# Row-sum split, reduction and normalisation steps of both attentions moved to a per-step plan with a configurable lag, plus new offsets for the statistics and shift inserts

A Trainium2 kernel in raw Bass for eight cores, reviewed for correctness before it was run.

## The reference

~~~python
import numpy as np
import jax
import jax.numpy as jnp
def _softmax(x, axis=-1):
    return jax.nn.softmax(x, axis=axis)
def _gelu(x):
    return jax.nn.gelu(x, approximate=True)
def _silu(x):
    return jax.nn.silu(x)
def _sigmoid(x):
    return jax.nn.sigmoid(x)
def _layernorm(x, axis=-1, eps=1e-5):
    m = jnp.mean(x, axis=axis, keepdims=True)
    v = jnp.var(x, axis=axis, keepdims=True)
    return (x - m) / jnp.sqrt(v + eps)
def _scatter_add(tgt, idx, src, axis=0):
    return tgt.at[idx].add(src)
def _segment_sum(src, seg, n):
    return jax.ops.segment_sum(src, seg, n)
kernel_name = 'mk_seq_postln_d1_jaxref_2048_37e4fd'
def setup_inputs(seed: int = 0):
    np.random.seed(seed)
    _w = jnp.asarray
    def _L0_attn_setup():
        import jax, jax.numpy as jnp
        import numpy as np
        D_MODEL = 2048
        HEADS = 16
        HEAD_DIM = D_MODEL // HEADS
        key = jax.random.key(seed)
        k1, k2, k3 = jax.random.split(key, 3)
        B, S = (1, 2048)
        x = jax.random.normal(k1, (B, S, D_MODEL), dtype=jnp.float32)
        Wqkv_w = jax.random.normal(k2, (D_MODEL + 2 * HEAD_DIM, D_MODEL), dtype=jnp.float32) * D_MODEL ** (-0.5)
        Wqkv_b = jnp.zeros((D_MODEL + 2 * HEAD_DIM,), dtype=jnp.float32)
        out_w = jax.random.normal(k3, (D_MODEL, D_MODEL), dtype=jnp.float32) * D_MODEL ** (-0.5)
        out_b = jnp.zeros((D_MODEL,), dtype=jnp.float32)
        return {'x': x, 'Wqkv_w': Wqkv_w, 'Wqkv_b': Wqkv_b, 'out_w': out_w, 'out_b': out_b}
    _L0_attn_in = _L0_attn_setup()
    def _L0_ffn_setup():
        import jax, jax.numpy as jnp
        import numpy as np
        N_HEAD = 16
        N_EMBD = 2048
        R = 8
        HEAD_DIM = N_EMBD // N_HEAD
        D_STD = HEAD_DIM - R
        THRESHOLD = 0.1
        B, T = (4, 1024)
        key = jax.random.key(seed)
        k1, k2, k3, k4, k5 = jax.random.split(key, 5)
        fused_dim = 2 * N_HEAD * D_STD + N_EMBD + 2 * N_HEAD * R
        x = jax.random.normal(k1, (B, T, N_EMBD), dtype=jnp.float32)
        Wa = jax.random.normal(k2, (N_EMBD, fused_dim), dtype=jnp.float32) * 0.02
        Wp = jax.random.normal(k3, (N_EMBD, N_EMBD), dtype=jnp.float32) * 0.02
        w_std = jax.random.uniform(k4, (N_HEAD,), dtype=jnp.float32, minval=0.3, maxval=0.7)
        w_rec = jax.random.uniform(k5, (N_HEAD,), dtype=jnp.float32)
        return {'x': x, 'Wa': Wa, 'Wp': Wp, 'w_std': w_std, 'w_rec': w_rec}
    _L0_ffn_in = _L0_ffn_setup()
    _d = {
        "L0_attn_x": _L0_attn_in["x"],
        "L0_attn_Wqkv_w": _L0_attn_in["Wqkv_w"],
        "L0_attn_Wqkv_b": _L0_attn_in["Wqkv_b"],
        "L0_attn_out_w": _L0_attn_in["out_w"],
        "L0_attn_out_b": _L0_attn_in["out_b"],
        "L0_ffn_Wa": _L0_ffn_in["Wa"],
        "L0_ffn_Wp": _L0_ffn_in["Wp"],
        "L0_ffn_w_std": _L0_ffn_in["w_std"],
        "L0_ffn_w_rec": _L0_ffn_in["w_rec"],
    }
    _x0 = _d["L0_attn_x"]
    _d["L0_attn_x"] = jax.random.normal(jax.random.fold_in(jax.random.key(seed), 1), (8, 2048, 2048), dtype=_x0.dtype)
    del _x0
    return _d
def reference(L0_attn_x, L0_attn_Wqkv_w, L0_attn_Wqkv_b, L0_attn_out_w, L0_attn_out_b, L0_ffn_Wa, L0_ffn_Wp, L0_ffn_w_std, L0_ffn_w_rec):
    def _L0_attn_ref(x, Wqkv_w, Wqkv_b, out_w, out_b):
        import jax, jax.numpy as jnp
        import numpy as np
        D_MODEL = 2048
        HEADS = 16
        HEAD_DIM = D_MODEL // HEADS
        B, S, _ = x.shape
        qkv = jnp.einsum('bsd,ed->bse', x, Wqkv_w) + Wqkv_b
        q = qkv[..., :D_MODEL]
        k = qkv[..., D_MODEL:D_MODEL + HEAD_DIM]
        v = qkv[..., D_MODEL + HEAD_DIM:]
        q = q.reshape(B, S, HEADS, HEAD_DIM)
        scale = 1.0 / np.sqrt(HEAD_DIM)
        scores = jnp.einsum('bqhd,bkd->bhqk', q, k) * scale
        min_val = jnp.finfo(scores.dtype).min
        causal = jnp.tril(jnp.ones((S, S), dtype=bool))
        scores = jnp.where(causal[None, None], scores, min_val)
        attn = jax.nn.softmax(scores, axis=-1)
        ctx = jnp.einsum('bhqk,bkd->bqhd', attn, v)
        ctx = ctx.reshape(B, S, D_MODEL)
        out = jnp.einsum('bsd,ed->bse', ctx, out_w) + out_b
        return out
    def _L0_ffn_ref(x, Wa, Wp, w_std, w_rec):
        import jax, jax.numpy as jnp
        import numpy as np
        N_HEAD = 16
        N_EMBD = 2048
        R = 8
        HEAD_DIM = N_EMBD // N_HEAD
        D_STD = HEAD_DIM - R
        THRESHOLD = 0.1
        B, T = (4, 1024)
        Bx, Tx, C = x.shape
        H, D, Ds, r = (N_HEAD, HEAD_DIM, D_STD, R)
        s_std = jnp.sqrt(jnp.clip(w_std, 1e-08, None))
        s_rec = jnp.sqrt(jnp.clip(w_rec, 1e-08, None))
        col_scale = jnp.concatenate([jnp.repeat(s_std, Ds), jnp.repeat(s_std, Ds), jnp.ones((C,), dtype=x.dtype), jnp.repeat(s_rec, r), jnp.repeat(s_rec, r)])
        Wb = Wa * col_scale[None, :]
        fused = x @ Wb
        q_std_end = H * Ds
        k_std_end = q_std_end + H * Ds
        v_end = k_std_end + C
        q_low_end = v_end + H * r
        def heads(t, d):
            return t.reshape(Bx, Tx, H, d).transpose(0, 2, 1, 3)
        Q_std = heads(fused[..., :q_std_end], Ds)
        K_std = heads(fused[..., q_std_end:k_std_end], Ds)
        V = heads(fused[..., k_std_end:v_end], D)
        Q_low = heads(fused[..., v_end:q_low_end], r)
        K_low = heads(fused[..., q_low_end:], r)
        use_ra = (w_rec > THRESHOLD)[None, :, None, None]
        q_tail = jnp.where(use_ra, K_low, Q_low)
        k_tail = jnp.where(use_ra, Q_low, K_low)
        Qf = jnp.concatenate([Q_std, q_tail], axis=-1)
        Kf = jnp.concatenate([K_std, k_tail], axis=-1)
        scale = 1.0 / jnp.sqrt(jnp.asarray(D, dtype=x.dtype))
        scores = jnp.einsum('bhtd,bhsd->bhts', Qf, Kf) * scale
        causal = jnp.tril(jnp.ones((Tx, Tx), dtype=bool))
        scores = jnp.where(causal[None, None], scores, jnp.finfo(scores.dtype).min)
        attn = jax.nn.softmax(scores, axis=-1)
        out = jnp.einsum('bhts,bhsd->bhtd', attn, V)
        y = out.transpose(0, 2, 1, 3).reshape(Bx, Tx, C)
        return y @ Wp
    x = L0_attn_x
    x = _layernorm(x + _L0_attn_ref(x, L0_attn_Wqkv_w, L0_attn_Wqkv_b, L0_attn_out_w, L0_attn_out_b), axis=-1)
    x = _layernorm(x + _L0_ffn_ref(x, L0_ffn_Wa, L0_ffn_Wp, L0_ffn_w_std, L0_ffn_w_rec), axis=-1)
    return x
~~~

## The kernel before

This version passed the check below.

Parts that the change does not touch are left out, as marked.

~~~python
import math
import contextlib
from collections import deque
import numpy as np
import concourse.bass as bass
import concourse.mybir as mybir
from concourse.bass_utils import run_bass_kernel_spmd
F32 = mybir.dt.float32
BF16 = mybir.dt.bfloat16
AF = mybir.ActivationFunctionType
ALU = mybir.AluOpType
AX = mybir.AxisListType
S = 2048
D = 2048
H = 16
NCH = D // 128
NJ = S // 128
NW = S // 512
ISQ = 1.0 / math.sqrt(128.0)
EPS = 1e-5
ENGINES = ("tensor", "vector", "scalar", "gpsimd", "sync")
CONST0 = 16928
# ... lines 23 to 27 left out
class Prog:
# ... lines 29 to 53 left out
    def pe(self, fn, waits=(), inc=True):
        return self.do("tensor", fn, waits=waits, inc="mm" if inc else None)
    def ve(self, fn, waits=()):
        return self.do("vector", fn, waits=waits, inc="ve")
# ... lines 58 to 65 left out
    def emit(self):
        nc = self.nc
        with contextlib.ExitStack() as es:
            handles = {n: es.enter_context(nc.semaphore(n)) for n in self.counts}
            with nc.Block() as block:
                for eng_name in ENGINES:
# ... lines 72 to 74 left out
                    def body(eng, items=items):
                        waited = {}
                        for fn, waits, inc, inc_by in items:
                            for (sname, val) in waits:
                                if waited.get(sname, 0) < val:
                                    eng.wait_ge(handles[sname], val)
                                    waited[sname] = val
# ... lines 82 to 93 left out
STEPS = head_steps()
NST = len(STEPS)
WIN_END = [max(i for i, s in enumerate(STEPS) if s[0] == w) for w in range(NW)]
WIN_BEG = [min(i for i, s in enumerate(STEPS) if s[0] == w) for w in range(NW)]
# ... lines 98 to 103 left out
def build_program():
    nc = bass.Bass("TRN2", target_bir_lowering=False)
    x_d = nc.dram_tensor("x", [S, D], F32, kind="ExternalInput")
    xT_d = nc.dram_tensor("xT", [NW, 128, NCH, 512], F32, kind="ExternalInput")
    wq_d = nc.dram_tensor("wq", [18, 128, NCH * 128], F32, kind="ExternalInput")
    bqk_d = nc.dram_tensor("bqk", [128, 18], F32, kind="ExternalInput")
    bv_d = nc.dram_tensor("bv", [128, 128], F32, kind="ExternalInput")
    wo_d = nc.dram_tensor("wo", [4, H, 128, 512], F32, kind="ExternalInput")
    bo_d = nc.dram_tensor("bo", [128, D], F32, kind="ExternalInput")
    wqk_d = nc.dram_tensor("wqk", [H, 2, 128, NCH * 128], F32, kind="ExternalInput")
    wv_d = nc.dram_tensor("wv", [H // 2, 128, NCH * 256], F32, kind="ExternalInput")
    wp_d = nc.dram_tensor("wp", [4, H, 128, 512], F32, kind="ExternalInput")
    csel_d = nc.dram_tensor("csel", [128, H], F32, kind="ExternalInput")
    wrec_d = nc.dram_tensor("wrecb", [128, H], F32, kind="ExternalInput")
    out_d = nc.dram_tensor("out", [S, D], F32, kind="ExternalOutput")
    x2_d = nc.dram_tensor("x2_res", [S, D], F32, kind="Internal")
    rr_d = nc.dram_tensor("rr_res", [2 * H, NW, 512], F32, kind="Internal")
    P = Prog(nc)
# ... lines 122 to 144 left out
    mbias = [const(f"mbias{i}", [128, 1], F32) for i in range(2)]
    lsum = [const(f"lsum{i}", [128, 1], F32) for i in range(2)]
    lsq = [const(f"lsq{i}", [128, 1], F32) for i in range(2)]
    lnm = [const(f"lnm{i}", [128, 1], F32) for i in range(2)]
# ... lines 149 to 165 left out
    hi1 = row("hi1", 36864, 512, BF16)
    lo1 = row("lo1", 37888, 512, BF16)
    cf1 = [row(f"cf1_{i}", 38912 + 2048 * i, 512, F32) for i in range(5)]
    cf1.append(row("cf1_5", 55296, 512, F32))
    rb1 = [row(f"rb1_{i}", 49152 + 2048 * i, 512, F32) for i in range(2)]
    r41 = row("r41", 53248, 512, F32)
    zs = [row(f"z{i}", 8192 * i, D, F32) for i in range(4)]
    x2bf = [row(f"x2bf{i}", 32768 + 4096 * i, D, BF16) for i in range(2)]
# ... lines 174 to 178 left out
    pt2 = [row(f"pt2_{i}", 28672 + 2048 * i, 1024, BF16) for i in range(4)]
    acc2 = row("acc2", 36864, 1024, F32)
    hi2 = row("hi2", 40960, 512, BF16)
    lo2 = row("lo2", 41984, 512, BF16)
    cf2 = [row(f"cf2_{i}", 43008 + 2048 * i, 512, F32) for i in range(5)]
    rb2 = [row("rb2", 53248, 512, F32)]
    r42 = row("r42", 55296, 512, F32)
    root = contextlib.ExitStack()
    def ps(name, cols):
        return root.enter_context(nc.psum_tensor(name, [128, cols], F32))
# ... lines 189 to 229 left out
    tok_strip = P.ve(lambda v: v.memset(strip[:, 96:128], 1.0), waits=[t0])
    tok_bqs = P.ve(lambda v: v.tensor_scalar_mul(bqs[:, :], bqk[:, 0:H], ISQ), waits=tok_small)
    t0 = P.ve(lambda v: v.tensor_scalar_max(csel[:, :], csel[:, :], 1e-8), waits=[tok_cs])
    tok_m01 = P.ve(lambda v: v.tensor_single_scalar(m01[:, :], wrecb[:, :], 0.1, ALU.is_gt),
                   waits=[tok_wr])
    tok_ck = P.ac(lambda s: s.activation(colk[:, :], csel[:, :], AF.Sqrt), waits=[t0])
    tok_cq = P.ac(lambda s: s.mul(colq[:, :], colk[:, :], ISQ), waits=[tok_ck])
    def gen_proj(lhs, rhs, waits_of, evac, free_after=None):
        b = next_pj()
        tok = None
        for c in range(NCH):
            wt = waits_of(c)
            if c == 0:
                wt = wt + [pj_free[b]]
            tok = P.pe(lambda t, c=c, b=b: t.matmul(pj[b][:, :], lhs(c), rhs(c),
                                                    start=(c == 0), stop=(c == NCH - 1)),
                       waits=wt, inc=(c == NCH - 1))
            if c == NCH - 1:
                pj_free[b] = evac(pj[b], tok)
                if free_after is not None:
                    free_after(tok)
            yield 1.0
    def run(gen):
        for _ in gen:
            pass
    class Att:
        def __init__(self, tag, row0, kbuf, qbuf, vbuf, ctx, pt, acc, hi, lo, cf, rb, r4,
                     bc_at, norm_at, bc_at_last, norm_at_last, rb_last,
                     cf_last):
            self.tag, self.row0 = tag, row0
            self.bc_at, self.norm_at, self.norm_at_last = bc_at, norm_at, norm_at_last
            self.bc_at_last = bc_at_last
            self.rb_last, self.cf_last = rb_last + [r4], cf_last
            self.rb_last_free, self.cf_last_free = [], []
            self.kbuf, self.qbuf, self.vbuf, self.ctx = kbuf, qbuf, vbuf, ctx
            self.pt, self.acc, self.hi, self.lo = pt, acc, hi, lo
            self.cf, self.rb, self.r4 = cf, rb, r4
            self.k_ok, self.q_ok, self.v_ok = {}, {}, {}
            self.s_done = {}
            self.pv_done = {}
            self.mb_ok, self.mh_ok = {}, {}
            self.s_tok = {}
            self.exp_tok = {}
            self.p_ok = {}
            self.pt_pe = [None] * 4
            self.pt_ve = [None] * 4
            self.c_free = None
            self.cf_ok = {}
            self.cf_free = [None] * len(cf)
            self.hl_src_read = None
            self.hl_free = None
            self.hi_ok = None
            self.lo_ok = None
            self.fold_ok = None
            self.l_tok = {}
            self.r_tok, self.ro_tok = {}, {}
# ... lines 286 to 294 left out
        def feed(self, target):
            while self.used < target:
                cost = next(self.stream, None) if self.stream is not None else None
                if cost is None:
                    self.stream = None
                    cost = target - self.used
                self.used += cost
                while self.inserts and self.inserts[0][0] <= self.used:
                    self.inserts.popleft()[1]()
        def insert(self, after, fn):
            self.inserts.append((self.used + after, fn))
            self.inserts = deque(sorted(self.inserts, key=lambda e: e[0]))
        def stats(self, h):
            b = pj_turn[0] % 2
            q, k = self.qbuf(h), self.kbuf(h)
            e = h % 2
            tm = P.pe(lambda t: t.matmul(pj[b][:, 0:S // 8], q[:, 0:S:16], k[:, 0:S:8],
                                         start=True, stop=True),
                      waits=[self.q_ok[(h, w)] for w in range(NW)] +
                            [self.k_ok[(h, w)] for w in range(NW)] + [pj_free[b]])
            self.mh_ok[h] = P.ve(lambda v: v.reduce_max(mhat[e][:, :], pj[b][:, 0:S // 8],
                                                        axis=AX.X), waits=[tm])
            pj_free[b] = self.mh_ok[h]
        def shift(self, h):
            if h in self.mb_ok:
                return
# ... lines 321 to 325 left out
            self.mb_ok[h] = P.ve(lambda v: v.reduce_max(mbias[e][:, :], pj[b][:, 0:128],
                                                        axis=AX.X, negate=True),
                                 waits=[tm, self.exp_tok.get((h - 1) * NST - 1)])
            pj_free[b] = self.mb_ok[h]
        def scores(self, g):
            h, i = g // NST, g % NST
            w, kind, chunk = STEPS[i]
            if i == 0:
                self.shift(h)
            sp = s_ps[g % 2]
            q, k = self.qbuf(h), self.kbuf(h)
            pcs = pieces(w, kind, chunk)
            def mm(t):
                last = None
                for (c, q0, o, n) in pcs:
                    last = t.matmul(sp[:, o:o + n], k[:, c * 128:(c + 1) * 128],
                                    q[:, w * 512 + q0:w * 512 + q0 + n], start=True, stop=True)
                return last
            self.s_tok[g] = P.pe(mm, waits=[self.q_ok[(h, w)], self.k_ok[(h, chunk // 4)],
                                            self.exp_tok.get(g - 2)] +
                                 ([bank_free[2 + 2 * (g % 2)], bank_free[3 + 2 * (g % 2)]]
                                  if g < 2 else []))
            if i in WIN_END:
                self.s_done[(h, w)] = self.s_tok[g]
            n = pcs[-1][2] + pcs[-1][3]
            b = g % 4
            pt = self.pt[b]
            self.exp_tok[g] = P.ac(lambda s: s.activation(pt[:, 0:n], sp[:, 0:n], AF.Exp,
                                                          bias=mbias[h % 2][:, :]),
                                   waits=[self.s_tok[g], self.mb_ok[h], self.pt_pe[b],
                                          self.pt_ve[b]] + (self.first_pt if g < 4 else []))
            ok = self.exp_tok[g]
            if kind != "full":
# ... lines 359 to 365 left out
        def sums(self, g):
            h, i = g // NST, g % NST
            w, kind, chunk = STEPS[i]
            acc = self.acc
# ... lines 370 to 372 left out
            if w == 0:
                if kind == "a":
                    t1 = P.ve(lambda v: v.tensor_copy(acc[:, 512:1024], pt[:, 0:512]),
                              waits=[ok, self.hl_src_read, self.fold_ok])
                    t = P.ve(lambda v: v.tensor_add(acc[:, 640:1024], acc[:, 640:1024],
                                                    pt[:, 512:896]), waits=[t1])
                else:
                    t1 = P.ve(lambda v: v.tensor_add(acc[:, 768:1024], acc[:, 768:1024],
                                                     pt[:, 0:256]), waits=[ok, self.acc_ok])
# ... lines 382 to 386 left out
            elif i == first + 1:
                p0, b0 = self.first_tile
                if kind == "full":
                    t = P.ve(lambda v: v.tensor_add(acc[:, :], p0[:, :], pt[:, :]),
                             waits=[ok, self.p_ok[g - 1], self.hl_src_read])
                else:
                    raise AssertionError
                self.pt_ve[b0] = t
# ... lines 395 to 397 left out
            elif kind == "a":
                P.ve(lambda v: v.tensor_add(acc[:, 0:512], acc[:, 0:512], pt[:, 0:512]),
                     waits=[ok, self.acc_ok])
                t = P.ve(lambda v: v.tensor_add(acc[:, 640:1024], acc[:, 640:1024],
                                                pt[:, 512:896]))
            else:
                P.ve(lambda v: v.tensor_add(acc[:, 256:512], acc[:, 256:512], pt[:, 0:256]),
                     waits=[ok, self.acc_ok])
# ... lines 406 to 408 left out
            self.pt_ve[g % 4] = t
            if i == WIN_END[w]:
                if w > 0:
                    t = P.ve(lambda v: v.tensor_add(acc[:, 0:512], acc[:, 0:512],
                                                    acc[:, 512:1024]), waits=[t])
                self.fold_ok = t
        def split_hi(self, w):
            src = self.acc[:, 512:1024] if w == 0 else self.acc[:, 0:512]
            self.hi_ok = P.ac(lambda s: s.copy(self.hi[:, :], src),
                              waits=[self.fold_ok, self.hl_free])
        def split_lo(self, w):
            src = self.acc[:, 512:1024] if w == 0 else self.acc[:, 0:512]
            self.lo_ok = P.ve(lambda v: v.tensor_sub(self.lo[:, :], src, self.hi[:, :]),
                              waits=[self.hi_ok, self.fold_ok, self.hl_free])
            self.hl_src_read = self.lo_ok
        def lsum(self, h, w):
            band = strip[:, 96 - 32 * w:224 - 32 * w]
            end = NW - 1 if h < H - 1 else NW - 2
            def mm(t):
                t.matmul(l_ps[:, :], band, self.hi[:, :], start=(w == 0), stop=False)
                return t.matmul(l_ps[:, :], band, self.lo[:, :], start=False, stop=(w == end))
            self.l_tok[h] = P.pe(mm, waits=[self.hi_ok, self.lo_ok, tok_strip] +
                                 ([self.r_tok.get(h - 1), bank_free[7]] if w == 0 else []))
            self.hl_free = self.l_tok[h]
        def recip(self, h):
            n = 128 if h < H - 1 else 96
            self.r_tok[h] = P.ve(lambda v: v.reciprocal(self.r4[0:n, :], l_ps[0:n, :]),
                                 waits=[self.l_tok[h], self.ro_tok.get(h - 1)])
            self.ro_tok[h] = P.dma("sync", f"{self.tag}ro", rr_d[self.row0 + h, 0:n // 32, :],
                                   self.r4[0:n:32, :], waits=[self.r_tok[h]])
        def rbuf(self, h, w):
            if h == H - 1:
                return self.rb_last[w], None
            n = (h * NW + w) % len(self.rb)
            return self.rb[n], n
        def cbuf(self, h, w):
            if h == H - 1 and self.cf_last[w] is not None:
                return self.cf_last[w], None
            n = (h * NW + w) % len(self.cf)
            return self.cf[n], n
        def bcast(self, h, w):
            rb, n = self.rbuf(h, w)
            free = self.rb_free[n] if n is not None else self.rb_last_free
            self.rb_ok[(h, w)] = P.dma("sync", f"{self.tag}bc{w}", rb[:, :],
                                       rr_d[self.row0 + h, w:w + 1, :].broadcast_to([128, 512]),
                                       waits=[self.ro_tok[h], free])
        def norm(self, h, w):
            rb, n = self.rbuf(h, w)
            cf, m = self.cbuf(h, w)
            t = P.ve(lambda v: v.tensor_mul(self.ctx[:, h * S + w * 512:h * S + (w + 1) * 512],
                                            cf[:, :], rb[:, :]),
                     waits=[self.rb_ok[(h, w)], self.cf_ok[(h, w)]] + self.ctx_guard)
            if n is not None:
                self.rb_free[n] = t
            if m is not None:
                self.cf_free[m] = t
            self.norm_tok[(h, w)] = t
        def tail(self):
            h, w = H - 1, NW - 1
            ones = strip[:, 96:97].broadcast_to([128, 128])
            def mm(t):
                t.matmul(l_ps[:, :], ones, self.hi[:, :], start=True, stop=False)
                return t.matmul(l_ps[:, :], ones, self.lo[:, :], start=False, stop=True)
            t = P.pe(mm, waits=[self.hi_ok, self.lo_ok, self.r_tok[h]])
            for i in range(NW - 1):
                self.norm(h, i)
            self.rb_ok[(h, w)] = P.ve(lambda v: v.reciprocal(self.r4[:, :], l_ps[:, :]),
                                      waits=[t, self.ro_tok[h]])
            self.norm(h, w)
        def values(self, g):
            h, i = g // NST, g % NST
            w, kind, chunk = STEPS[i]
            pt = self.pt[g % 4]
            pcs = pieces(w, kind, chunk)
            beg, end = i == WIN_BEG[w], i == WIN_END[w]
            def mm(t):
                last = None
                for n_, (c, q0, o, n) in enumerate(pcs):
                    last = t.matmul(c_ps[:, q0:q0 + n], self.vbuf(h)[:, c * 128:(c + 1) * 128],
                                    pt[:, o:o + n], start=(beg and n_ == 0),
                                    stop=(end and n_ == 1))
                return last
            t = P.pe(mm, waits=[self.p_ok[g], self.v_ok[(h, chunk)], self.v_ok[(h, chunk + 1)]] +
                     ([self.c_free, bank_free[6]] if beg else []))
            self.pt_pe[g % 4] = t
            self.pv_done[h] = t
            if end:
                cf, m = self.cbuf(h, w)
                self.c_free = P.ac(lambda s: s.copy(cf[:, :], c_ps[:, :]),
                                   waits=[t, self.cf_free[m] if m is not None else
                                          self.cf_last_free])
                self.cf_ok[(h, w)] = self.c_free
        L_AT = {4: 0, 6: 1, 12: 2}
        def side(self, g):
            h, i = g // NST, g % NST
            if i in WIN_END:
                self.split_lo(WIN_END.index(i))
            if h > 0:
                norm_at = self.norm_at if h < H - 1 else self.norm_at_last
                bc_at = self.bc_at if h < H - 1 else self.bc_at_last
                if i == 1:
                    self.recip(h - 1)
                if i in norm_at:
                    self.norm(h - 1, norm_at[i])
                if i in bc_at:
                    self.bcast(h - 1, bc_at[i])
            if h == H - 1:
                if i == 14:
                    self.recip(h)
                    for w in range(NW - 1):
                        self.bcast(h, w)
        def run(self, target):
            n = H * NST
            self.scores(0)
            for g in range(n):
                h, i = g // NST, g % NST
                if g + 1 < n:
                    self.scores(g + 1)
                if i in WIN_END:
                    self.split_hi(WIN_END.index(i))
                self.side(g)
                self.feed(target(h, i))
                self.values(g)
                if i in self.L_AT:
                    self.lsum(h, self.L_AT[i])
                if i == 0 and h > 0:
                    self.lsum(h - 1, 3)
    at1 = Att("a1", 0, lambda h: kT, lambda h: q1[h % 2], lambda h: v1, bufA, pt1, acc1, hi1,
              lo1, cf1, rb1, r41, {3: 0, 4: 1, 6: 2, 7: 3}, {6: 0, 7: 1, 9: 2, 10: 3},
              {3: 0, 4: 1, 7: 2, 9: 3}, {6: 0, 8: 1, 10: 2, 12: 3},
              [row(f"rl1_{i}", 24576 + 2048 * i, 512, F32) for i in range(3)], [None] * NW)
    def xt(c, w):
        return bufB[:, c * S + w * 512:c * S + (w + 1) * 512]
    def load_ws(n, src, tok_free):
        ws_tok[n % 3] = P.dma("gpsimd", f"ws{n % 3}", ws[n % 3][:, :], src, waits=[tok_free])
    wo_tok, wp_tok = [], []
    def load_big(buf, src, tok_free):
        return [P.dma("gpsimd", f"big{ew}",
                      buf[:, ew * H * 512:(ew + 1) * H * 512].rearrange("p (h e) -> p h e", h=H),
                      src[ew, :, :, :].rearrange("h p e -> p h e"), waits=[tok_free])
                for ew in range(4)]
    def q1_group(h, w):
        wt = ws[h % 3]
        lw = ws_tok[h % 3]
        def evac(b, tok):
            at1.q_ok[(h, w)] = P.ac(lambda s: s.activation(
                q1[h % 2][:, w * 512:(w + 1) * 512], b[:, :], AF.Identity,
                bias=bqs[:, h:h + 1], scale=ISQ),
                waits=[tok, tok_bqs, at1.s_done.get((h - 2, w))])
            return at1.q_ok[(h, w)]
        def after(tok):
            if w == NW - 1 and h + 3 < H:
                load_ws(h + 3, wq_d[h + 3, :, :], tok)
            if w == NW - 1 and h == H - 1:
                wo_tok.extend(load_big(bufB, wo_d, tok))
                load_ws(0, wqk_d[0, 0, :, :], tok)
                load_ws(1, wqk_d[0, 1, :, :], tok)
# ... lines 566 to 568 left out
    def k1_group(w):
        def evac(b, tok):
            t = P.ac(lambda s: s.activation(kT[:, w * 512:(w + 1) * 512], b[:, :], AF.Identity,
                                            bias=bqk[:, 16:17]), waits=[tok] + tok_small)
            for h in range(H):
                at1.k_ok[(h, w)] = t
            return t
        return gen_proj(lambda c: wk1[:, c * 128:(c + 1) * 128], lambda c: xt(c, w),
                        lambda c: [tok_wk, tok_x[(w, c)]], evac)
    def v1_group(w):
        b = next_pj()
        t = None
        for j in range(4):
            def mm(te, j=j):
                last = None
                for c in range(NCH):
                    s0 = c * S + w * 512 + j * 128
                    last = te.matmul(pj[b][:, j * 128:(j + 1) * 128], bufB[:, s0:s0 + 128],
                                     wv1[:, c * 128:(c + 1) * 128],
                                     start=(c == 0), stop=(c == NCH - 1))
                return last
            t = P.pe(mm, waits=[tok_wv, tok_x[(w, NCH - 1)], pj_free[b]])
        o = 4 * w * 128
        t = P.ve(lambda v: v.tensor_add(
            v1[:, o:o + 512].rearrange("p (j f) -> p j f", j=4),
            pj[b][:, :].rearrange("p (j f) -> p j f", j=4),
            bv[:, :].unsqueeze(1).broadcast_to([128, 4, 128])), waits=[t] + tok_small)
        for j in range(4):
            for h in range(H):
                at1.v_ok[(h, 4 * w + j)] = t
        pj_free[b] = t
    kv_end = [None]
    for w in range(NW):
        run(k1_group(w))
        v1_group(w)
        run(q1_group(0, w))
    kv_end[0] = P.tok("mm")
    at1.stats(0)
    run(q1_group(1, 0))
    at1.shift(0)
    run(q1_group(1, 1))
    at1.used = 32.0
    def stream1():
        for h in range(1, H):
            for w in range(2 if h == 1 else 0, NW):
                for u in q1_group(h, w):
                    yield u
                if w == NW - 1:
                    at1.insert(7.0, lambda h=h: at1.stats(h))
                    at1.insert(11.5, lambda h=h: at1.shift(h))
                    yield 0.0
    at1.stream = stream1()
    LEAD1 = 36.0
    def target1(h, i):
        return 64.0 * h + LEAD1 + 64.0 * (i + 1) / NST
    ztok = [None] * 4
    tok_bo = P.dma("sync", "bo", bo[:, :], bo_d[:, :], waits=[kv_end[0], at1.v_ok[(0, NJ - 1)]])
    at1.run(target1)
    def outproj(att, ctx, wbuf, w_tok, resid, first_z, zfree, bias_tok, finish, hooks):
        turn = [0]
        state = {"zrel": [None] * 4, "sq": None}
        def next_bank():
            b = turn[0] % 8
            turn[0] += 1
            return b
        def heads(b, j, ew, hs, waits, inc):
            def mm(t):
                last = None
                for h in hs:
                    last = t.matmul(banks[b], ctx[:, h * S + j * 128:h * S + (j + 1) * 128],
                                    wbuf[:, (ew * H + h) * 512:(ew * H + h + 1) * 512],
                                    start=(h == 0), stop=(h == H - 1))
                return last
            return P.pe(mm, waits=waits, inc=inc)
        def load_z(j, waits):
            ztok[j % 4] = P.dma("sync", f"zl{j % 4}", zs[j % 4][:, :],
                                resid[j * 128:(j + 1) * 128, :], waits=waits)
        def add_bias(j):
            if bias_tok is not None:
                z = zs[j % 4]
                ztok[j % 4] = P.gp(lambda g: g.tensor_add(z[:, :], z[:, :], bo[:, :]),
# ... lines 650 to 666 left out
        def layernorm(j):
            e = j % 2
            z = zs[j % 4]
            cs, cq = cols(j)
            a = P.ve(lambda v: v.reduce_sum(lsum[e][:, :], cs[:, :], axis=AX.X),
                     waits=[state[("stt", j)]])
            a = P.ve(lambda v: v.tensor_scalar_mul(lnm[e][:, :], lsum[e][:, :], -1.0 / D),
                     waits=[a])
            a = P.ve(lambda v: v.tensor_scalar(lms[e][:, :], lnm[e][:, :], lnm[e][:, :], EPS,
# ... lines 676 to 686 left out
        for ew in range(4):
            bs = [next_bank() for _ in range(4)]
            if ew == 0:
                for j in range(4):
                    heads(bs[j], j, 0, range(H - 1),
                          [att.norm_tok[(H - 2, NW - 1)], w_tok[0], bank_free[bs[j]]], False)
                    if j == 0:
                        att.tail()
                        for jj in first_z:
                            load_z(jj, zfree + [att.norm_tok[(H - 1, NW - 2)]])
                        bank_free[7] = att.rb_ok[(H - 1, NW - 1)]
                        for jj in range(4):
                            add_bias(jj)
                ts = [heads(bs[j], j, 0, [H - 1], [att.norm_tok[(H - 1, NW - 1)]], True)
                      for j in range(4)]
                for j in range(4):
                    evict(bs[j], j, 0, ts[j])
            else:
                for j in range(4):
                    t = heads(bs[j], j, ew, range(H), [w_tok[ew], bank_free[bs[j]]], True)
# ... lines 707 to 729 left out
    zsq4 = [const(f"zq4_{i}", [128, 4], F32) for i in range(4)]
    n1 = H * NST
    for i in (0, 1):
        bank_free[i] = pj_free[i]
        bank_free[2 + i] = at1.exp_tok[n1 - 2]
        bank_free[4 + i] = at1.exp_tok[n1 - 1]
    bank_free[6] = at1.c_free
    def slot(h, which):
        return (2 * h + which) % 3
    blend_ok = {}
    def blend(h):
        qt = ws[slot(h, 0)][:, :].rearrange("p (c e) -> p c e", c=NCH)[:, :, 120:128]
        kt = ws[slot(h, 1)][:, :].rearrange("p (c e) -> p c e", c=NCH)[:, :, 120:128]
        lt = ltmp[:, :].rearrange("p (c e) -> p c e", c=NCH)
        a = P.ve(lambda v: v.tensor_sub(lt, kt, qt),
                 waits=[ws_tok[slot(h, 0)], ws_tok[slot(h, 1)], tok_m01, blend_ok.get(h - 1)])
        a = P.ve(lambda v: v.tensor_scalar_mul(lt, lt, m01[:, h:h + 1]), waits=[a])
        P.ve(lambda v: v.tensor_add(qt, qt, lt), waits=[a])
        blend_ok[h] = P.ve(lambda v: v.tensor_sub(kt, kt, lt), waits=[a])
    x2t_ok = [None] * NJ
    st1 = {"bf": [None, None], "tp": [None, None]}
    def finish1(j, z, tok):
        jb = j % 2
        tok_store = P.dma("sync", f"st{j % 4}", x2_d[j * 128:(j + 1) * 128, :], z[:, :],
                          waits=[tok])
        tok_bf = P.ac(lambda s: s.copy(x2bf[jb][:, :], z[:, :]),
                      waits=[tok, st1["tp"][jb]])
        st1["tp"][jb] = P.dma(
            "sync", f"tp{jb}",
            bufA[:, :].rearrange("p (c s) -> p c s", c=NCH)[:, :, j * 128:(j + 1) * 128],
            x2bf[jb][:, :].rearrange("p (c f) -> p c f", c=NCH),
            waits=[tok_bf], transpose=True)
        x2t_ok[j] = st1["tp"][jb]
        return [tok_store, tok_bf]
    zrel1, c1_end = outproj(at1, bufA, bufB, wo_tok, x_d, range(4),
                            [at1.pv_done[H - 1], at1.acc_ok], tok_bo, finish1,
                            {8: lambda: blend(0)})
    tok_wv2 = [P.dma("gpsimd", "lwk", wv2[:, :], wv_d[0, :, :], waits=[P.tok("gp")])]
    at2 = Att("a2", H, lambda h: k2[h % 2], lambda h: q2[h % 2], lambda h: v2[h % 3], bufB, pt2,
              acc2, hi2, lo2, cf2, rb2, r42, {3: 0, 5: 1, 7: 2, 9: 3}, {5: 0, 7: 1, 9: 2, 11: 3},
              {3: 0, 6: 1, 8: 2, 10: 3}, {6: 0, 8: 1, 10: 2, 12: 3},
              [row(f"rl2_{i}", 2048 * i, 512, F32) for i in range(3)],
              [None, row("cl2", 12288, 512, F32), None, None])
    at2.ctx_guard = [c1_end]
    at2.first_pt = zrel1[0] + zrel1[1] + zrel1[2] + zrel1[3]
    pj_free[0], pj_free[1] = bank_free[0], bank_free[1]
    def x2_waits(w):
        return [x2t_ok[4 * w + j] for j in range(4)]
    zguard = {("q", 0): zrel1[0], ("k", 0): zrel1[0], ("k", 1): zrel1[2], ("q", 1): zrel1[3]}
    vguard = [zrel1[1], zrel1[1] + zrel1[2], zrel1[2]]
    def qk2_group(h, w, kind):
        which = 0 if kind == "q" else 1
        wt = ws[slot(h, which)]
        buf = (q2 if kind == "q" else k2)[h % 2]
        col = (colq if kind == "q" else colk)
        def evac(b, tok):
            prev = at2.s_done.get((h - 2, w if kind == "q" else NW - 1))
            t = P.ac(lambda s: s.activation(buf[:, w * 512:(w + 1) * 512], b[:, :], AF.Copy,
                                            scale=col[:, h:h + 1]),
                     waits=[tok, tok_cq, prev] + zguard[(kind, h % 2)])
            (at2.q_ok if kind == "q" else at2.k_ok)[(h, w)] = t
            return t
        def after(tok):
            if w == NW - 1:
                n = 2 * h + which + 3
                if n < 2 * H:
                    load_ws(n, wqk_d[n // 2, n % 2, :, :], tok)
                    if n % 2 == 1:
                        at2.insert(42.0, lambda: blend(n // 2))
                if h == H - 1 and kind == "k":
                    wp_tok.extend(load_big(bufA, wp_d, tok))
        return gen_proj(lambda c: wt[:, c * 128:(c + 1) * 128],
                        lambda c: bufA[:, c * S + w * 512:c * S + (w + 1) * 512],
                        lambda c: [blend_ok[h]] + x2_waits(w), evac, after)
    def v2_pair(g, t0):
        b = next_pj()
        tok = None
        for n in range(2 * NCH):
            tt, c = n // NCH, n % NCH
            s0 = c * S + (t0 + tt) * 128
            wt = [tok_wv2[0], x2t_ok[t0 + tt]] + ([pj_free[b]] if n == 0 else [])
            tok = P.pe(lambda t, tt=tt, c=c, s0=s0: t.matmul(
                pj[b][:, tt * 256:(tt + 1) * 256], bufA[:, s0:s0 + 128],
                wv2[:, c * 256:(c + 1) * 256], start=(c == 0), stop=(c == NCH - 1)),
                waits=wt, inc=(n == 2 * NCH - 1))
            if n == 2 * NCH - 1:
                for i in range(2):
# ... lines 817 to 819 left out
                    te = P.ve(lambda v, src=src, dst=dst: v.tensor_copy(dst, src),
                              waits=[tok, at2.pv_done.get(h - 3)] + vguard[h % 3])
                    at2.v_ok[(h, t0)] = te
                    at2.v_ok[(h, t0 + 1)] = te
                pj_free[b] = te
                if t0 == NJ - 2 and g + 1 < H // 2:
                    tok_wv2[0] = P.dma("gpsimd", "lwk", wv2[:, :], wv_d[g + 1, :, :], waits=[tok])
            yield 0.5
    for w in range(3):
        run(qk2_group(0, w, "q"))
    for w in range(3):
        run(qk2_group(0, w, "k"))
    for t in range(0, 12, 2):
        run(v2_pair(0, t))
    run(qk2_group(0, 3, "q"))
    run(qk2_group(0, 3, "k"))
    at2.inserts.clear()
    at2.stats(0)
    run(v2_pair(0, 12))
    at2.shift(0)
    run(v2_pair(0, 14))
    blend(1)
    def stream2():
        for h in range(1, H):
            for kind in ("q", "k"):
                for w in range(NW):
                    for u in qk2_group(h, w, kind):
                        yield u
            at2.insert(7.0, lambda h=h: at2.stats(h))
            at2.insert(11.5, lambda h=h: at2.shift(h))
            if h % 2 == 0:
                for t in range(0, NJ, 2):
                    for u in v2_pair(h // 2, t):
                        yield u
    at2.stream = stream2()
    def begin2(h):
        return 384.0 * (h // 2) + (128.0 if h % 2 else 0.0)
    def lead2(h):
        return 36.0 if h % 2 else 0.0
    def target2(h, i):
        a = begin2(h) + lead2(h)
        b = begin2(h + 1) + lead2(h + 1)
        return a + (b - a) * (i + 1) / NST
    at2.run(target2)
    for i in (0, 1):
        bank_free[i] = pj_free[i]
        bank_free[2 + i] = at2.exp_tok[n1 - 2]
        bank_free[4 + i] = at2.exp_tok[n1 - 1]
    bank_free[6] = at2.c_free
    ztok[0] = ztok[1] = ztok[2] = ztok[3] = None
    stored = [None] * 4
    def finish2(j, z, tok):
        stored[j % 4] = P.dma("sync", f"st{j % 4}", out_d[j * 128:(j + 1) * 128, :], z[:, :],
                              waits=[tok])
        return [stored[j % 4]]
    outproj(at2, bufB, bufA, wp_tok, x2_d, range(4),
            [at2.pv_done[H - 1], at2.acc_ok], None, finish2, {})
    P.do("sync", lambda e: None, waits=stored)
    P.do("gpsimd", lambda e: None, waits=stored)
# ... lines 879 to 881 left out
_NC_CACHE = None
def kernel(L0_attn_x, L0_attn_Wqkv_w, L0_attn_Wqkv_b, L0_attn_out_w, L0_attn_out_b,
           L0_ffn_Wa, L0_ffn_Wp, L0_ffn_w_std, L0_ffn_w_rec):
    global _NC_CACHE
    if _NC_CACHE is None:
        _NC_CACHE = build_program()
# ... lines 888 to 905 left out
    for h in range(H):
        q = np.concatenate([wa[:, h * 120:(h + 1) * 120],
                            wa[:, 5888 + h * 8:5888 + (h + 1) * 8]], axis=1)
        k = np.concatenate([wa[:, nstd + h * 120:nstd + (h + 1) * 120],
                            wa[:, 6016 + h * 8:6016 + (h + 1) * 8]], axis=1)
        heads.append(np.stack([chunked(q), chunked(k)]))
    base = {
        "wq": np.stack([chunked(wqT[:, e * 128:(e + 1) * 128]) for e in range(18)]),
# ... lines 914 to 927 left out
    for b in range(8):
        m = dict(base)
        m["x"] = np.ascontiguousarray(x[b])
        m["xT"] = np.ascontiguousarray(
            x[b].T.reshape(NCH, 128, NW, 512).transpose(2, 1, 0, 3))
        in_maps.append(m)
    res = run_bass_kernel_spmd(nc, in_maps, core_ids=list(range(8)))
    out = np.stack([res.results[b]["out"] for b in range(8)], axis=0).astype(np.float32)
    return out
~~~

## The change

The change replaces the hard-wired `side` and `L_AT` schedule with a `plan()` table, so each attention can choose when its row-sum split, the ones-matmul, the broadcasts and the normalisations are issued. The first attention, and the last head of the second, delay the split by one step. The ScalarE copy `split_hi` then sits behind one more exponential instead of stalling on the VectorE fold. Broadcasts and normalisations of the first attention are spread wider, and the shift reduction is issued later after its statistics matmul.

~~~diff
--- before.py
+++ after.py
@@ -253,10 +253,11 @@
         for _ in gen:
             pass
     class Att:
         def __init__(self, tag, row0, kbuf, qbuf, vbuf, ctx, pt, acc, hi, lo, cf, rb, r4,
-                     bc_at, norm_at, bc_at_last, norm_at_last, rb_last,
-                     cf_last):
+                     lag, lag_last, l_at, bc_at, norm_at, bc_at_last,
+                     norm_at_last, rb_last, cf_last):
+            self.lag, self.lag_last, self.l_at = lag, lag_last, l_at
             self.tag, self.row0 = tag, row0
             self.bc_at, self.norm_at, self.norm_at_last = bc_at, norm_at, norm_at_last
             self.bc_at_last = bc_at_last
             self.rb_last, self.cf_last = rb_last + [r4], cf_last
@@ -497,46 +498,75 @@
                 self.c_free = P.ac(lambda s: s.copy(cf[:, :], c_ps[:, :]),
                                    waits=[t, self.cf_free[m] if m is not None else
                                           self.cf_last_free])
                 self.cf_ok[(h, w)] = self.c_free
-        L_AT = {4: 0, 6: 1, 12: 2}
-        def side(self, g):
-            h, i = g // NST, g % NST
-            if i in WIN_END:
-                self.split_lo(WIN_END.index(i))
-            if h > 0:
-                norm_at = self.norm_at if h < H - 1 else self.norm_at_last
-                bc_at = self.bc_at if h < H - 1 else self.bc_at_last
-                if i == 1:
-                    self.recip(h - 1)
-                if i in norm_at:
-                    self.norm(h - 1, norm_at[i])
-                if i in bc_at:
-                    self.bcast(h - 1, bc_at[i])
-            if h == H - 1:
-                if i == 14:
-                    self.recip(h)
+        def plan(self):
+            out = {}
+            def put(g, what, h, w=None):
+                out.setdefault(g, []).append((what, h, w))
+            for h in range(H):
+                g0 = h * NST
+                last = h == H - 1
+                lag = self.lag_last if last else self.lag
+                for w in range(NW):
+                    if last and w == NW - 1:
+                        continue
+                    put(g0 + WIN_END[w] + lag, "split", h, w)
+                    put(g0 + self.l_at[w] + (lag if w < NW - 1 else 0), "lsum", h, w)
+                if last:
+                    put(g0 + 14 + lag, "recip", h)
                     for w in range(NW - 1):
-                        self.bcast(h, w)
+                        put(g0 + 14 + lag, "bcast", h, w)
+                else:
+                    g1 = g0 + NST
+                    norm_at = self.norm_at if h < H - 2 else self.norm_at_last
+                    bc_at = self.bc_at if h < H - 2 else self.bc_at_last
+                    put(g1 + 1, "recip", h)
+                    for w in range(NW):
+                        put(g1 + norm_at[w], "norm", h, w)
+                    for w in range(NW):
+                        put(g1 + bc_at[w], "bcast", h, w)
+            return out
         def run(self, target):
             n = H * NST
+            plan = self.plan()
             self.scores(0)
             for g in range(n):
                 h, i = g // NST, g % NST
                 if g + 1 < n:
                     self.scores(g + 1)
-                if i in WIN_END:
-                    self.split_hi(WIN_END.index(i))
-                self.side(g)
+                todo = plan.get(g, [])
+                for what, hh, w in todo:
+                    if what == "split":
+                        self.split_hi(w)
+                for what, hh, w in todo:
+                    if what == "split":
+                        self.split_lo(w)
+                early = i == 1 and self.l_at[NW - 1] == NST + 1
+                if early:
+                    for what, hh, w in todo:
+                        if what == "lsum":
+                            self.lsum(hh, w)
+                for what, hh, w in todo:
+                    if what == "recip":
+                        self.recip(hh)
+                for what, hh, w in todo:
+                    if what == "norm":
+                        self.norm(hh, w)
+                for what, hh, w in todo:
+                    if what == "bcast":
+                        self.bcast(hh, w)
                 self.feed(target(h, i))
                 self.values(g)
-                if i in self.L_AT:
-                    self.lsum(h, self.L_AT[i])
-                if i == 0 and h > 0:
-                    self.lsum(h - 1, 3)
+                if not early:
+                    for what, hh, w in todo:
+                        if what == "lsum":
+                            self.lsum(hh, w)
+            self.split_hi(NW - 1)
+            self.split_lo(NW - 1)
     at1 = Att("a1", 0, lambda h: kT, lambda h: q1[h % 2], lambda h: v1, bufA, pt1, acc1, hi1,
-              lo1, cf1, rb1, r41, {3: 0, 4: 1, 6: 2, 7: 3}, {6: 0, 7: 1, 9: 2, 10: 3},
-              {3: 0, 4: 1, 7: 2, 9: 3}, {6: 0, 8: 1, 10: 2, 12: 3},
+              lo1, cf1, rb1, r41, 1, 1, (4, 6, 12, 21), (4, 5, 8, 11), (8, 11, 14, 16),
+              (4, 5, 8, 11), (8, 11, 14, 16),
               [row(f"rl1_{i}", 24576 + 2048 * i, 512, F32) for i in range(3)], [None] * NW)
     def xt(c, w):
         return bufB[:, c * S + w * 512:c * S + (w + 1) * 512]
     def load_ws(n, src, tok_free):
@@ -613,10 +643,10 @@
             for w in range(2 if h == 1 else 0, NW):
                 for u in q1_group(h, w):
                     yield u
                 if w == NW - 1:
-                    at1.insert(7.0, lambda h=h: at1.stats(h))
-                    at1.insert(11.5, lambda h=h: at1.shift(h))
+                    at1.insert(6.0, lambda h=h: at1.stats(h))
+                    at1.insert(13.5, lambda h=h: at1.shift(h))
                     yield 0.0
     at1.stream = stream1()
     LEAD1 = 36.0
     def target1(h, i):
@@ -765,10 +795,10 @@
                             [at1.pv_done[H - 1], at1.acc_ok], tok_bo, finish1,
                             {8: lambda: blend(0)})
     tok_wv2 = [P.dma("gpsimd", "lwk", wv2[:, :], wv_d[0, :, :], waits=[P.tok("gp")])]
     at2 = Att("a2", H, lambda h: k2[h % 2], lambda h: q2[h % 2], lambda h: v2[h % 3], bufB, pt2,
-              acc2, hi2, lo2, cf2, rb2, r42, {3: 0, 5: 1, 7: 2, 9: 3}, {5: 0, 7: 1, 9: 2, 11: 3},
-              {3: 0, 6: 1, 8: 2, 10: 3}, {6: 0, 8: 1, 10: 2, 12: 3},
+              acc2, hi2, lo2, cf2, rb2, r42, 0, 1, (4, 6, 12, 20), (3, 5, 7, 9), (5, 7, 9, 11),
+              (3, 6, 8, 10), (6, 8, 10, 12),
               [row(f"rl2_{i}", 2048 * i, 512, F32) for i in range(3)],
               [None, row("cl2", 12288, 512, F32), None, None])
     at2.ctx_guard = [c1_end]
     at2.first_pt = zrel1[0] + zrel1[1] + zrel1[2] + zrel1[3]
@@ -845,9 +875,9 @@
                 for w in range(NW):
                     for u in qk2_group(h, w, kind):
                         yield u
             at2.insert(7.0, lambda h=h: at2.stats(h))
-            at2.insert(11.5, lambda h=h: at2.shift(h))
+            at2.insert(13.5, lambda h=h: at2.shift(h))
             if h % 2 == 0:
                 for t in range(0, NJ, 2):
                     for u in v2_pair(h // 2, t):
                         yield u
~~~

## The check

The check is the build for the chip, then a run in the instruction-level simulator with its race detector on. The run must end, and the outputs must be finite and agree with the reference within bounds. The ways it can end:

A. it passes
B. a data race: two accesses to the same memory (SBUF, PSUM or DRAM) that nothing orders, a PSUM bank conflict among them
C. a semaphore race: a wait that different increments can meet, or an increment or clear that is not ordered with a wait and can change what the wait sees
D. deadlock or hang: instructions wait on each other for ever, whether the build finds the cycle, the simulator stops, or the run times out
E. NaN or inf turns up in an output or on the way
F. wrong values: finite, but they differ from the reference by more than the check allows
G. a read of memory that was never written or still holds another tile's data, or an access out of bounds
H. the build refuses the kernel: no space, an operand or instruction that the hardware rules do not allow, or a check of the builder such as low-precision accumulation
I. the chip stops the program with an error

## The review, before the run

With windows of 2, 4, 6 and 8 steps, `NST` is 20, `WIN_BEG` is 0, 2, 6, 12 and `WIN_END` is 1, 5, 11, 19. The old `L_AT = {4: 0, 6: 1, 12: 2}` agrees with this.

**`acc` against the delayed split (highest risk).** `run` calls `self.scores(g + 1)` before it handles the plan entries of step g. No visible code calls `sums`. The old `run` needed `fold_ok` of the final step at g = n-1, after the last `scores` call. So `sums(g)` must be issued inside `scores(g)`, in the omitted lines. The `fold_ok` wait of the window-0 copy fits this, because it covers a fold whose split has not yet been issued.

The first step of a window w > 0 only records `first_tile`. The second writes the whole accumulator with `v.tensor_add(acc[:, :], p0[:, :], pt[:, :])`. It waits on `self.hl_src_read`, a Python value read when the instruction is issued.

- Lag 0, window 0: the split is issued at g = 1, after `scores(2)`. `sums(3)` comes at g = 2 and picks up the new `hl_src_read`. This is safe.
- Lag 1, window 0: the split is issued at g = 2, after `scores(3)`. `sums(3)` is already in the VectorE stream with an old `hl_src_read`, which is None in head 0.
- Windows 1 and 2 repeat this: the splits at g = 6 and g = 12 follow `sums(7)` and `sums(13)`.

`split_hi(0)` on ScalarE reads `acc[:, 512:1024]` and waits only for `fold_ok` (from `sums(1)`) and `hl_free`. ScalarE order puts it after exp(3). `sums(3)` on VectorE waits for `p_ok[3]` and `p_ok[2]`, which also follow exp(3) or earlier.

Neither waits for the other, so a ScalarE read and a VectorE write of the same SBUF bytes are unordered. `split_lo` then comes after `sums(3)` on VectorE and subtracts from already overwritten sums, so the denominators would also be wrong. The second attention meets the same case in its last head, where `lag_last` is 1.

Window 3 is safe with lag 1. Its source is `acc[:, 0:512]`, and the next head's window 0 writes only columns 512 and up. Its split at step 20 precedes `sums(23)`.

**`hi`/`lo` and `l_ps`.** In the first attention the splits fall at 2, 6, 12, 20 and the sums at 5, 7, 13, 21. Each split waits for `hl_free` of an `lsum` issued earlier. At step 21 the `early` branch issues `lsum(h, 3)` before `recip(h)`, so `l_tok[h]` is final. The next head's first `lsum` waits for `r_tok`. The second attention splits at 19, sums at 20 and takes the reciprocal at 21. Safe.

**Last head.** Window 3 is left out of the plan and split after the loop, before `tail` reads `hi_ok` and `lo_ok`. `lsum(2)` at 13 precedes `recip` at 15. Safe.

**`rb` and `cf` reuse.** In the first attention `rb1` has two buffers. Norm 0 and broadcast 2 share step 8, norm 1 and broadcast 3 share step 11, and norms are issued first. `cf1` has six buffers. Window 2 of head h+1 reuses window 0 of head h, normalised at 8, before `values` at 11. The second attention keeps its former broadcast and normalisation positions for heads 0 to 14. Safe.

**Statistics and shift.** Offsets 6.0, 7.0 and 13.5 fall inside the following 16-unit projection group, so the other `pj` bank is used and `pj_free` is passed on. In the first attention the shift lands at step 12, and for head 1 of the second at step 17. Both precede the next head's first scores.

**Deadlock.** ScalarE waits for an earlier fold, and VectorE then waits for `hi_ok`. No cycle appears. Shapes, dtypes and DMA patterns are unchanged.

**Least trusted place:** `put(g0 + WIN_END[w] + lag, "split", h, w)` with lag 1, together with `scores(g + 1)` running first.

Chances: A 4%, B 84%, C 1%, D 2%, E 1%, F 7%, G 1%, H 0%, I 0%.

Forecast: B.

## The result

The version failed with a data race.

~~~text
RaceCondition: Single-core race (core 0)
WRITE(acc1_88) without proper synchronization with prior op READ(acc1_88) which is Activation instruction #18, but this WRITE is only synchronized with Activation instructions through #17.
Prior Instruction I-16184 : ACT TensorCopy out=[dt.bfloat16@hi1_89_set:[[512, 128], [1, 512]]] in=[dt.float32@acc1_88_set+512:[[1024, 128], [1, 512]]]  update:S[ac]++1
Current Instruction I-12093 : DVE TensorTensor out=[dt.float32@acc1_88_set:[[1024, 128], [1, 1024]]] in=[dt.bfloat16@pt1_2_86_set:[[1024, 128], [1, 1024]], dt.bfloat16@pt1_3_87_set:[[1024, 128], [1, 1024]]] op=AluOpType.add  update:S[ve]++1
~~~

## The repair

A later version passed the same check. Against the failing version:

~~~diff
--- before.py
+++ after.py
@@ -357,19 +357,18 @@
                                           self.pt_ve[b]] + (self.first_pt if g < 4 else []))
             ok = self.exp_tok[g]
             if kind != "full":
                 step = pcs[1][2]
                 blk = pt[:, 0:2 * step].rearrange("p (b n) -> p b n", b=2)[:, :, 0:128]
                 ok = P.gp(lambda g_: g_.affine_select(
                     out=blk, in_=blk, pattern=[[0, 2], [1, 128]], compare_op=ALU.is_ge,
                     fill=0.0, base=0, channel_multiplier=-1), waits=[ok])
             self.p_ok[g] = ok
-            self.sums(g)
         def sums(self, g):
             h, i = g // NST, g % NST
             w, kind, chunk = STEPS[i]
             acc = self.acc
             pt = self.pt[g % 4]
             ok = self.p_ok[g]
             first = WIN_BEG[w]
             if w == 0:
                 if kind == "a":
@@ -524,29 +523,35 @@
                     for w in range(NW):
                         put(g1 + norm_at[w], "norm", h, w)
                     for w in range(NW):
                         put(g1 + bc_at[w], "bcast", h, w)
             return out
         def run(self, target):
             n = H * NST
             plan = self.plan()
             self.scores(0)
+            self.sums(0)
             for g in range(n):
                 h, i = g // NST, g % NST
                 if g + 1 < n:
                     self.scores(g + 1)
                 todo = plan.get(g, [])
+                lag = self.lag if h < H - 1 or i == 0 else self.lag_last
+                if lag == 0 and g + 1 < n:
+                    self.sums(g + 1)
                 for what, hh, w in todo:
                     if what == "split":
                         self.split_hi(w)
                 for what, hh, w in todo:
                     if what == "split":
                         self.split_lo(w)
+                if lag == 1 and g + 1 < n:
+                    self.sums(g + 1)
                 early = i == 1 and self.l_at[NW - 1] == NST + 1
                 if early:
                     for what, hh, w in todo:
                         if what == "lsum":
                             self.lsum(hh, w)
                 for what, hh, w in todo:
                     if what == "recip":
                         self.recip(hh)
                 for what, hh, w in todo:
~~~

## Which parts matter

Each of these was run through the same check:

- only the part of the repair at lines 533 to 533 (from `for g in range(n):`) of the failing version: failed with a data race ("RaceCondition: Single-core race (core 0) / WRITE(acc1_88) without proper synchronization with prior op WRITE(acc1_88) which is DVE instruction #13, but this WRITE is only synchronized with DVE instructions through #12. / Prior Instruction I-12086 : DVE TensorTensor out=[dt.float32@acc1_88_set+640:[[1024, 128], [1, 384]]] in=[dt.float32@acc1_88_set+640:[[1024, 128], [1, 384]], dt.bfloat16@pt1_0_84_set+512:[[1024, 128], [1, 384]]] op=AluOpType.add  update:S[ve]++1")
- only the part of the repair at lines 538 to 538 (from `for what, hh, w in todo:`) of the failing version: failed with a data race, as before
- the repair without its part at lines 366 to 366 (from `self.sums(g)`) of the failing version: failed with a data race ("RaceCondition: Single-core race (core 0) / WRITE(acc1_88) without proper synchronization with prior op WRITE(acc1_88) which is DVE instruction #13, but this WRITE is only synchronized with DVE instructions through #12. / Prior Instruction I-12086 : DVE TensorTensor out=[dt.float32@acc1_88_set+640:[[1024, 128], [1, 384]]] in=[dt.float32@acc1_88_set+640:[[1024, 128], [1, 384]], dt.bfloat16@pt1_0_84_set+512:[[1024, 128], [1, 384]]] op=AluOpType.add  update:S[ve]++1")
- the repair without its part at lines 544 to 544 (from `early = i == 1 and self.l_at[NW - 1] == NST + 1`) of the failing version: failed with a data race ("RaceCondition: Single-core race (core 0) / READ(acc1_88) without proper synchronization with prior op WRITE(acc1_88) which is DVE instruction #12, but this READ is only synchronized with DVE instructions through #11. / Prior Instruction I-12084 : DVE TensorCopy out=[dt.float32@acc1_88_set+512:[[1024, 128], [1, 512]]] in=[dt.bfloat16@pt1_0_84_set:[[1024, 128], [1, 512]]]  update:S[ve]++1")

## Why

**The fault.** The change moved the splits of the first attention, and of the second attention's last head, to a later step. The row-sum code that overwrites the split's source stayed where it was. Three lines matter:

- `put(g0 + WIN_END[w] + lag, "split", h, w)`, with a lag of 1 for the first attention;
- `self.scores(g + 1)`, which `run` issues before the plan entries of step g;
- `self.sums(g)` at the end of `scores`, a line left out of the first listing that the repair shows being removed.

`sums` waits on `self.hl_src_read`, a Python attribute read when the instruction is issued. Only `split_lo` sets it.

Before the change, the window-0 split was issued at g = 1. `sums(3)` was issued at g = 2 and picked up that `lo_ok`. With lag 1, step g = 2 runs `scores(3)`, and inside it `sums(3)`, before `split_hi(0)` and `split_lo(0)`. In head 0 `hl_src_read` is then still None.

**The tool's numbers.** The visible ScalarE instructions count out as follows:

- `colk` and `colq` are 1 and 2.
- Four key and four query evacuations reach 10, and two for head 1 reach 12.
- exp(0), exp(1) and exp(2) are 13 to 15.
- The window-0 context copy is 16, exp(3) is 17 and `split_hi(0)` is 18.

The next query evacuation comes later. `used` starts at 32 and grows by whole units, so it is only 46 after the feed at g = 2 (target 45.6), short of 48. This count assumes that the omitted setup holds no other ScalarE instruction.

The reported write is `acc[:, :]` from `pt1_2` and `pt1_3`, which is `sums(3)`. Its latest ScalarE wait is `p_ok[3]`, so it is ordered through #17 and not #18. The prior read, `acc1` at offset 512, is `split_hi(0)`.

**The repair.** It takes `self.sums(g)` out of `scores` and issues the sums from `run`. For lag 1, `self.sums(g + 1)` now follows the splits. `sums(3)` therefore captures the window-0 `lo_ok`, which itself waits for `hi_ok`. Both reads of `acc` finish before the overwrite. This is a cure: a real wait is added, and `split_lo` no longer comes after the overwrite in VectorE order.

**The parts.** They work together.

- Adding only `self.sums(0)`, or keeping the call inside `scores`, issues `sums(0)` twice. The second copy does not wait for the first pass's add, which is the DVE #13 message.
- Adding only the lag-0 branch leaves the first attention's order unchanged, so the old race returns.
- Dropping the lag-1 branch leaves `sums(1)` unissued there, so `fold_ok` is None at the split. The unordered read of DVE #12 is then most likely `split_hi(0)`, although the printed text does not name the reader.

Dropping `self.sums(0)` or the lag-0 branch alone was not run.

The repair leaves the lag values, the `l_at`, broadcast and normalisation offsets, the plan, and the 6.0 and 13.5 inserts as they were. The repaired version passes with them, so none of them fails once the sums are issued in the repaired order.

**Not settled.** One race is printed. By the code, windows 1 and 2, later heads and the second attention's last head (`lag_last` is 1) meet the same order, but no run reports them separately. Why the repair uses `self.lag` at step 0 of the last head is not shown either.

## On a chip

Yes, by the code: `split_lo` stands after the overwrite on VectorE, so the denominators of windows 0 to 2, where their split lags, would be built from the next window's partial sums. The ScalarE read could also meet the VectorE write half done, since the Trainium skill, "Trainium Architecture — The Big Picture", says engines run in parallel and unsynchronised access to the same memory is a real hazard. No chip run is shown.

## The review in hindsight

The review named the right letter and the exact pair of instructions. The deciding step was: "Lag 1, window 0: the split is issued at g = 2, after `scores(3)`. `sums(3)` is already in the VectorE stream with an old `hl_src_read`, which is None in head 0."

The call to `sums` was left out of the listing. The review inferred its place from the old `run`, which needed `fold_ok` at the last step after the last `scores` call. The repair confirms this by removing `self.sums(g)` from `scores`.

The review also showed that `p_ok[3]` gives no order against the split, because exp(3) precedes `split_hi(0)` on ScalarE. The tool says the same with "through #17" against #18. The parts it cleared (offsets, inserts, buffer reuse) stay unchanged in the version that passes. No real flaw stands out.

## What to carry to other kernels

When a schedule change delays a reader, find the next writer of the same buffer and check that it is still issued after that reader and waits for it. A wait taken from a Python attribute holds only what was stored when the instruction was issued, so a reader issued later leaves the writer with an old token or None. Trace one window with the real lag through issue order, since each lag value is a separate case: here lag 1 raced where the earlier order had passed.
